# A change to a kernel

A Trainium2 kernel in Tile for eight cores. Each change is traced through the code before it is run; then its result is given, and at the end why.

## The inputs

From the reference program:

~~~python
kernel_name = 'mk_adaln_d1_jaxref_r4_8f7cc7'
_drawn_inputs = setup_float32
def setup_float32(seed: int=0):
    np.random.seed(seed)
    _w = jnp.asarray
    def _L0_attn_setup():
        import jax, jax.numpy as jnp
        import numpy as np
        import math
        DIM = 256
        H = 16
        DK = DIM // H
        SEG = 128
        NN = 2
        DIL = 4
        B, L = (2, 2048)
        def _attn(q, k, v):
            scores = jnp.einsum('bshqd,bshkd->bshqk', q, k) / math.sqrt(q.shape[-1])
            a = jax.nn.softmax(scores, axis=-1)
            return jnp.einsum('bshqk,bshkd->bshqd', a, v)
        key = jax.random.key(0)
        ks = jax.random.split(key, 9)
        scale = 1.0 / math.sqrt(DIM)
        def lin(k):
            return jax.random.normal(k, (DIM, DIM), jnp.float32) * scale
        return {'x': jax.random.normal(ks[0], (B, L, DIM), jnp.float32), 'Wq': lin(ks[1]), 'bq': jnp.zeros((DIM,), jnp.float32), 'Wk': lin(ks[2]), 'bk': jnp.zeros((DIM,), jnp.float32), 'Wv': lin(ks[3]), 'bv': jnp.zeros((DIM,), jnp.float32), 'Wo': lin(ks[4]), 'bo': jnp.zeros((DIM,), jnp.float32)}
    _L0_attn_in = _L0_attn_setup()
    def _L0_ffn_setup():
        import jax, jax.numpy as jnp
        import numpy as np
        B, N, D, E, R, K = (4, 512, 256, 8, 64, 2)
        key = jax.random.key(0)
        ks = jax.random.split(key, 5)
        scale = 0.02
        return {'x': jax.random.normal(ks[0], (B, N, D), dtype=jnp.float32), 'gate_w': jax.random.normal(ks[1], (D, E), dtype=jnp.float32) * scale, 'Wu': jax.random.normal(ks[2], (E, D, R), dtype=jnp.float32) * scale, 'Wv': jax.random.normal(ks[3], (E, D, R), dtype=jnp.float32) * scale, 'Wo': jax.random.normal(ks[4], (E, R, D), dtype=jnp.float32) * scale}
    _L0_ffn_in = _L0_ffn_setup()
    _L0_c = _w((lambda *s: np.random.randn(*s).astype(np.float32) * 0.05)(8, 256))
    _L0_wmod = _w((lambda *s: np.random.randn(*s).astype(np.float32) * 0.05)(256, 6 * 256) * 256 ** (-0.5))
    _d = {'L0_attn_x': _L0_attn_in['x'], 'L0_attn_Wq': _L0_attn_in['Wq'], 'L0_attn_bq': _L0_attn_in['bq'], 'L0_attn_Wk': _L0_attn_in['Wk'], 'L0_attn_bk': _L0_attn_in['bk'], 'L0_attn_Wv': _L0_attn_in['Wv'], 'L0_attn_bv': _L0_attn_in['bv'], 'L0_attn_Wo': _L0_attn_in['Wo'], 'L0_attn_bo': _L0_attn_in['bo'], 'L0_ffn_gate_w': _L0_ffn_in['gate_w'], 'L0_ffn_Wu': _L0_ffn_in['Wu'], 'L0_ffn_Wv': _L0_ffn_in['Wv'], 'L0_ffn_Wo': _L0_ffn_in['Wo'], 'L0_c': _L0_c, 'L0_wmod': _L0_wmod}
    _x0 = _d['L0_attn_x']
    _d['L0_attn_x'] = jax.random.normal(jax.random.fold_in(jax.random.key(0), 1), (8, 2048, 256), dtype=_x0.dtype)
    del _x0
    return _d
def setup_float32(seed=0):
    import zlib
    import numpy as np
    out = dict(_drawn_inputs(seed))
    spreads = {'L0_attn_bq': (0.0, 0.8),
     'L0_attn_bk': (0.0, 0.8),
     'L0_attn_bv': (0.0, 0.1),
     'L0_attn_bo': (0.0, 0.332)}
    factors = {'L0_ffn_gate_w': 8.0, 'L0_ffn_Wu': 8.0, 'L0_ffn_Wv': 8.0, 'L0_ffn_Wo': 8.0}
    for name, (base, spread) in spreads.items():
        noise = np.random.default_rng([zlib.crc32(name.encode()), seed]).standard_normal(out[name].shape)
        drawn = base * np.exp(spread * noise) if base else spread * noise
        out[name] = jnp.asarray(drawn.astype(out[name].dtype))
    for name, factor in factors.items():
        out[name] = (out[name] * factor).astype(out[name].dtype)
    return out
def setup_inputs():
    return {k: jnp.asarray(v).astype(jnp.bfloat16) for k, v in setup_float32(0).items()}
~~~

## The kernel

This version passes the check below. Parts that the changes do not touch are left out, as marked.

~~~python
import ml_dtypes
import numpy as np
import concourse.bass as bass
from concourse import mybir
from concourse.libnrt import (
    PhysicalAddress,
    get_dma_mask_from_physical,
    logical_to_physical_core_id,
)
BF = mybir.dt.bfloat16
F32 = mybir.dt.float32
U32, I32 = mybir.dt.uint32, mybir.dt.int32
ACT = mybir.ActivationFunctionType
ALU = mybir.AluOpType
AX = mybir.AxisListType
ENG = mybir.EngineType
ALL = ("core_a", "core_b", "hbm")
NSEG, NH, DK = 16, 16, 16
OFFS = (-2, 1, -1, 2)
EPS = 1e-5
CHUNKS = ((0, 4), (4, 4), (8, 4), (12, 2), (14, 1), (15, 1))
X2B = 3
EXP_NS = 478
RZ_MIN, RZ_MAX = 2.0 ** -57, 2.0 ** 57
PE_RATE = 1.95
def input_shard_spec():
    return {
        "L0_attn_x": (ALL, None, None),
        "L0_c": (ALL, None),
    }
def kernel(tc, ins, outs):
# ... lines 32 to 34 left out
    V, S, G, T = nc.vector, nc.scalar, nc.gpsimd, nc.tensor
# ... lines 36 to 54 left out
    cst_d = nc.inline_tensor(cst_np, "cst")
    import contextlib
    with contextlib.ExitStack() as ex:
        cp = ex.enter_context(tc.sbuf_pool(name="const", bufs=1))
        wk = ex.enter_context(tc.sbuf_pool(name="work", bufs=2))
        psS = ex.enter_context(tc.psum_pool(name="psS", bufs=4))
        psO = ex.enter_context(tc.psum_pool(name="psO", bufs=2))
        psM = ex.enter_context(tc.psum_pool(name="psM", bufs=2))
        rp = ex.enter_context(tc.tile_pool(name="rp", bufs=1, space=bass.MemoryType.DRAM))
        dr = ex.enter_context(tc.tile_pool(name="dr", bufs=2, space=bass.MemoryType.DRAM))
        def const(shape, dt, name):
            return cp.tile(shape, dt, name=name)
# ... lines 67 to 78 left out
        wof = const([128, 4, 256], BF, "wof")
        cst = const([128, 12], F32, "cst")
        idt = const([128, 2, 128], BF, "idt")
        sel = const([8, 4, 128], BF, "sel")
        gmask = const([24, 3, 8], F32, "gmask")
        ident, ident4 = idt[:, 0], idt[:, 1]
        mE, mO, epsc = cst[:, 0:1], cst[:, 1:2], cst[:, 2:3]
        iota8 = cst[:, 4:12]
        bq, bk, bv, bo_c = (bcols[:, i] for i in range(4))
        wz = const([128, 256], BF, "wz")
        G.memset(wz[:], 0.0)
        pwz = psO.tile([128, 512], F32, name="pwz", tag="O")
        def warm(n, dst=None):
            d = pwz[:, 0:256] if dst is None else dst
            for _ in range(n):
                T.matmul(d, wz[:, 0:128], wz[:, 0:d.shape[-1]], start=True, stop=True)
        warm(16)
        D = nc.sync.dma_start
        wmod_d = ins["L0_wmod"].rearrange("(k p) n -> p k n", p=128)
        def load_x(g):
            D(x_sb[:, g * 4:(g + 1) * 4, :],
              x_d[0, g * 512:(g + 1) * 512, :].rearrange("(t p) c -> p t c", p=128))
        def load_w(t, n):
            D(t[:], ins["L0_attn_" + n].rearrange("(k p) n -> p k n", p=128))
        S.dma_start(c_col[:], ins["L0_c"][0, :].rearrange("(k p) -> p k", p=128))
        S.dma_start(cst[:], cst_d[:])
        load_x(0)
        S.dma_start(wmod[:, :, 0:512], wmod_d[:, :, 0:512])
# ... lines 107 to 128 left out
        D(gmask[:], gm_d[:])
        kT = const([128, 2, 2048], BF, "kT")
        kd = const([128, 2, 19, 2, 32], BF, "kd")
        qEO = const([128, 2, NSEG, 2, 128], BF, "qEO")
        v_sb = const([128, NSEG, NH, 17], BF, "v_sb")
        VD = const([128, NSEG, 4, NH * 17], BF, "VD")
# ... lines 135 to 138 left out
        V.memset(v_sb[:, :, :, 16:17], 1.0)
        def zero_vd(eng, segs):
            for s in segs:
                eng.memset(VD[:, s], 0.0)
                for s_, g in ((0, 0), (0, 2), (1, 0), (14, 3), (15, 1), (15, 3)):
                    if s_ == s:
                        eng.memset(VDh[32 * g:32 * g + 32, s, g, :, 16:17], 1.0)
        zero_vd(G, range(6))
        ec = const([128, 2], F32, "ec")
        rc = const([128, 2], F32, "rc")
        scf = const([128, 2], F32, "scf")
        schl = const([128, 2, 2], BF, "schl")
        schf = const([128, 2, 2], F32, "schf")
        mod = const([128, 12], F32, "mod")
        ca = const([128, 2], F32, "ca")
        cb = const([128, 2], F32, "cb")
        bqkf = const([128, 2, 2], F32, "bqkf")
        bqf, bkf = bqkf[:, 0], bqkf[:, 1]
        S.activation(ec[:], c_col[:], ACT.Exp, scale=-1.0)
        V.tensor_scalar(ec[:], ec[:], 1.0, None, ALU.add)
        V.reciprocal(rc[:], ec[:])
        V.tensor_tensor(scf[:], c_col[:], rc[:], ALU.mult)
        V.tensor_copy(schl[:, :, 0], scf[:])
        V.tensor_tensor(schl[:, :, 1], scf[:], schl[:, :, 0], ALU.subtract)
        def mod_cols(j0, j1):
            pm = psM.tile([128, 512], F32, name="pm", tag="m")
            for j in range(j0, j1):
                for k in range(2):
                    T.matmul(pm[:, 2 * (j - j0):2 * (j - j0) + 2], wmod[:, k, j * 128:(j + 1) * 128], schl[:, k],
                             start=k == 0, stop=k == 1)
            V.tensor_reduce(mod[:, j0:j1], pm[:, 0:2 * (j1 - j0)].rearrange("p (j i) -> p j i", i=2), AX.X, ALU.add)
        mod_cols(0, 4)
        warm(18)
        sa, sb = mod[:, 0:2], mod[:, 6:8]
        V.tensor_scalar(ca[:], mod[:, 2:4], 1.0, None, ALU.add)
        def ln_scale(mv, n, name):
            va = wk.tile([128, n], F32, name=name + "_va")
            rs = wk.tile([128, n], F32, name=name + "_rs")
            nm = wk.tile([128, n], F32, name=name + "_nm")
            V.tensor_scalar(va[:], mv[:, :, 1], EPS, None, ALU.add)
            V.tensor_scalar(rs.bitcast(I32), va.bitcast(I32), -0.5, float(0x5F3759DF), ALU.mult, ALU.add)
            for _ in range(2):
                V.tensor_tensor(nm[:], rs[:], rs[:], ALU.mult)
                V.scalar_tensor_tensor(nm[:], nm[:], -0.5, va[:], ALU.mult, ALU.mult)
                V.scalar_tensor_tensor(rs[:], nm[:], 1.5, rs[:], ALU.add, ALU.mult)
            V.scalar_tensor_tensor(nm[:], mv[:, :, 0], -1.0, rs[:], ALU.mult, ALU.mult)
            return rs, nm
        def ln_apply(eng, src_of, n, mv, name):
            rs, nm = ln_scale(mv, n, name)
            xh = wk.tile([128, n, 256], BF, name=name + "_xh")
            for t in range(n):
                eng.tensor_scalar(xh[:, t], src_of(t), rs[:, t:t + 1], nm[:, t:t + 1], ALU.mult, ALU.add)
            return xh, rs
        def transpose_mod(xh, hT, ct, n, scale, bias, on_act=False):
            pt = psM.tile([128, n * 128], BF, name="pt", tag="m")
            for t in range(n):
                T.transpose(pt[:, t * 128:(t + 1) * 128], xh[:, t, ct * 128:(ct + 1) * 128], ident)
            if on_act:
                S.activation(hT[:, ct], pt[:], ACT.Identity, bias=bias[:, ct:ct + 1], scale=scale[:, ct:ct + 1])
            else:
                V.tensor_scalar(hT[:, ct], pt[:], scale[:, ct:ct + 1], bias[:, ct:ct + 1], ALU.mult, ALU.add)
        clk = dict(pe=0.0, act=0.0, dve=0.0, cols=0)
        def pe(cols):
            clk["pe"] += cols / PE_RATE
            clk["cols"] += cols
        slots = [0.0, 0.0]
        def dve(ns, evac=True):
            clk["dve"] = max(clk["dve"], clk["pe"] + 180) + ns
            if evac:
                slots.append(clk["dve"])
            return max(0.0, clk["dve"] + 150 - clk["pe"])
        def act_evac(ns):
            clk["act"] = max(clk["act"], clk["pe"] + 180) + ns
            slots.append(clk["act"])
        def stats1(g):
            st = wk.tile([128, 4, 6], F32, name="st1")
            mv = wk.tile([128, 4, 2], F32, name="mv1")
            for t in range(4):
                V.bn_stats(st[:, t], x_sb[:, g * 4 + t])
                V.bn_aggr(mv[:, t], st[:, t])
            return mv
        def qkv(g):
            first = g == 0
            mv = stats1(g)
            if not first:
                zero_vd(G, range(4 * g + 2, min(4 * g + 6, NSEG)))
                clk["dve"] += 1640
                yield 2500
            xh, _ = ln_apply(V if first else G, lambda t: x_sb[:, g * 4 + t], 4, mv, "l1")
            yield 5000
            hT = wk.tile([128, 2, 512], BF, name="l1_hT")
            for ct in range(2):
                transpose_mod(xh, hT, ct, 4, ca, sa, on_act=first and ct == 1)
                pe(512)
                d = dve(452)
                if first:
                    warm(5 + 3 * ct)
                if ct == 1:
                    done.add(("t", g))
                yield d if ct else 0
            if first:
                V.tensor_copy(bqkf[:], bcols[:, 0:2])
            def k_part(ct):
                cs = slice(ct * 128, ct * 128 + 128)
                pk = psM.tile([128, 512], F32, name="pk", tag="m")
                for k in range(2):
                    T.matmul(pk[:], wkk[:, k, cs], hT[:, k], start=k == 0, stop=k == 1)
                pe(1024)
                dve(658)
                sl = slice(g * 512, (g + 1) * 512)
                if first:
                    S.activation(kT[:, ct, sl], pk[:], ACT.Identity, bias=bkf[:, ct:ct + 1])
                else:
                    V.tensor_scalar(kT[:, ct, sl], pk[:], bkf[:, ct:ct + 1], None, ALU.add)
                src = kT[:, ct, sl].rearrange("p (n t) -> p n t", t=128)[:, :, 0:128:4]
                eng = V if first else G
                eng.tensor_copy(kd[:, ct, g * 4:g * 4 + 4, 1], src)
                eng.tensor_copy(kd[:, ct, g * 4 + 3:g * 4 + 7, 0], src)
            def q_part(ct):
                cs = slice(ct * 128, ct * 128 + 128)
                pq = psM.tile([128, 512], F32, name="pq", tag="m")
                for k in range(2):
                    T.matmul(pq[:], wq[:, k, cs], hT[:, k], start=k == 0, stop=k == 1)
                pe(1024)
                dve(658)
                dve(526, False)
                qt = wk.tile([128, 4, 128], BF, name="qt")
                V.tensor_scalar(qt[:], pq.rearrange("p (n t) -> p n t", t=128), bqf[:, ct:ct + 1], None, ALU.add)
                eng = V
                eng.tensor_scalar(qEO[:, ct, g * 4:g * 4 + 4, 0], qt[:], mE, None, ALU.mult)
                eng.tensor_scalar(qEO[:, ct, g * 4:g * 4 + 4, 1], qt[:], mO, None, ALU.mult)
            def v_part(t2):
                pv = psM.tile([128, 2, 256], F32, name="pv", tag="m")
                for t in range(2):
                    tt = t2 * 2 + t
                    for k in range(2):
                        T.matmul(pv[:, t], hT[:, k, tt * 128:(tt + 1) * 128], wv[:, k], start=k == 0, stop=k == 1)
                pe(1024)
                s0 = g * 4 + t2 * 2
                S.activation(v_sb[:, s0:s0 + 2, :, 0:16], pv.rearrange("p t (h d) -> p t h d", d=16), ACT.Identity)
                act_evac(478)
            k_part(0)
            yield 300
            q_part(0)
            if first:
                warm(10)
            done.add(("half", g))
            yield 300
            if not first:
                k_part(1)
                yield 300
                q_part(1)
                yield 300
            for t2 in range(2):
                v_part(t2)
                if first:
                    warm(6)
                yield 300
            for gi, off in enumerate(OFFS):
                n0 = max(g * 4, off)
                n1 = min(g * 4 + 4, NSEG + off)
                (S if first and gi % 2 else nc.sync).dma_start(VD[32 * gi:32 * gi + 32, n0 - off:n1 - off, gi, :],
                                                             v_sb[0:128:4, n0:n1].rearrange("p s h d -> p s (h d)"))
            done.add(("v", g))
            if first:
                yield 0
                k_part(1)
                yield 0
                q_part(1)
                warm(8)
            done.add(g)
            yield 300
            for t2 in range(2):
                px = psM.tile([128, 2, 2, 128], BF, name="px", tag="m")
# ... lines 313 to 315 left out
                pe(512)
                s0 = g * 4 + t2 * 2
                S.activation(xT[:, s0:s0 + 2], px[:], ACT.Identity)
                act_evac(478)
                yield 0
        done = set()
        okb = const([128, NSEG, 80], BF, "okb")
        okm = const([128, 1], F32, "okm")
# ... lines 324 to 343 left out
        WG = const([128, 2, 8], F32, "WG")
        gofs = const([128, 4, 16], F32, "gofs")
        def setup():
# ... lines 347 to 350 left out
            for k in range(2):
                for i in range(2):
                    V.tensor_scalar(scb[:, k, i], ones[:], schf[:, k, i:i + 1], None, ALU.mult)
            mod_cols(4, 12)
            V.tensor_scalar(cb[:], mod[:, 8:10], 1.0, None, ALU.add)
            yield dve(700) + 200
            for i, col in enumerate((512, 1280)):
                pg = psM.tile([128, 256], F32, name="pg", tag="m")
# ... lines 359 to 362 left out
                g1 = wk.tile([128, 256], F32, name="g1", bufs=1)
                g2 = wk.tile([128, 256], F32, name="g2", bufs=1)
                g3 = wk.tile([128, 256], F32, name="g3", bufs=1)
# ... lines 366 to 383 left out
            pb = psM.tile([128, 256], F32, name="pb", tag="m")
# ... lines 385 to 392 left out
            pc = psM.tile([128, 64], F32, name="pc", tag="m")
# ... lines 394 to 401 left out
            pw2 = psM.tile([128, 2, 2, 128], BF, name="pw2", tag="m")
# ... lines 403 to 407 left out
            pwg = psM.tile([128, 2, 16], F32, name="pwg", tag="m")
# ... lines 409 to 414 left out
            gsg = wk.tile([128, 2], F32, name="gsg", bufs=1)
            gac = wk.tile([128, 2], F32, name="gac", bufs=1)
            V.tensor_scalar(gsg[:], mod[:, 4:6], 0.0, 2.0, ALU.is_ge, ALU.mult)
            V.tensor_scalar(gac[:], mod[:, 4:6], 0.25, None, ALU.max)
            V.scalar_tensor_tensor(gac[:], mod[:, 4:6], -1.0, gac[:], ALU.mult, ALU.max)
            V.scalar_tensor_tensor(gac[:], gsg[:], 1.0, gac[:], ALU.subtract, ALU.mult)
            yield dve(700) + 200
            pbc = psM.tile([128, 64], F32, name="pbc", tag="m")
# ... lines 423 to 426 left out
            bcol = wk.tile([128, 2, 3], F32, name="bcol", bufs=1)
            V.tensor_copy(bcol[:, :, 1], pbc[:, 0:2])
            V.tensor_tensor(bcol[:, :, 0], bcol[:, :, 1], bvf[:, 1], ALU.add)
            V.tensor_scalar(bcol[:, :, 1], bcol[:, :, 1], 0.25, None, ALU.mult)
            V.tensor_tensor(bcol[:, :, 0:2], bcol[:, :, 0:2], gac.unsqueeze(2).to_broadcast([128, 2, 2]), ALU.mult)
            V.tensor_copy(bcol[:, :, 2], sb)
            bhl = wk.tile([128, 2, 2, 3], BF, name="bhl", bufs=1)
# ... lines 434 to 436 left out
            pg6 = psM.tile([128, 64], F32, name="pg6", tag="m")
            for k in range(2):
                T.matmul(pg6[0:24, 0:6], Gx[:, k], bhl[:, k].rearrange("p i v -> p (i v)"), start=k == 0, stop=k == 1)
            e3 = wk.tile([24, 3], F32, name="e3", bufs=1)
            V.tensor_reduce(e3[:], pg6[0:24, 0:6].rearrange("p (i v) -> p v i", i=2), AX.X, ALU.add)
            r3 = wk.tile([24, 2, 3, 8], BF, name="r3", bufs=1)
            rf = wk.tile([24, 3, 8], F32, name="rf", bufs=1)
# ... lines 444 to 447 left out
            pgc = psM.tile([128, 64], F32, name="pgc", tag="m")
            for i in range(2):
                T.matmul(pgc[:, 0:24], ones[0:24, :], r3[:, i].rearrange("p v e -> p (v e)"), start=i == 0, stop=i == 1)
            go = wk.tile([128, 24], F32, name="go", bufs=1)
# ... lines 452 to 454 left out
            V.tensor_copy(gofs[:, 3, 0:8], go[:, 16:24])
            done.add("setup")
            yield dve(700) + 200
        def scores(s, ct, rg):
            Sp = psS.tile([128, 2, 256], F32, name="Sp", tag="S")
            rows = slice(32 * rg, 32 * rg + 32)
            q = qEO[rows, ct, s].rearrange("p e t -> p (e t)")
            T.matmul(Sp[:, 0], kT[rows, ct, s * 128:(s + 1) * 128], q, start=True, stop=True)
            T.matmul(Sp[:, 1], kd[rows, ct, s + 1:s + 3].rearrange("p a b t -> p (a b t)"), q,
                     start=True, stop=True)
            return Sp
        def probs(Sp):
            P = wk.tile([128, 2, 2, 128], BF, name="P", bufs=6)
            S.activation(P.rearrange("p c e t -> p (c e t)"), Sp.rearrange("p c t -> p (c t)"), ACT.Exp, scale=0.25)
            return P
        def values(O, s, ct, half, r, P):
            for e in range(2):
                j = 2 * r + e
                h = ct * 8 + half * 4 + j
                T.matmul(O[:, j * 85:j * 85 + 17], P[:, 0, e], v_sb[:, s, h, :], start=True, stop=True)
                T.matmul(O[:, j * 85 + 17:j * 85 + 85], P[:, 1, e],
                         VD[:, s, :, h * 17:(h + 1) * 17], start=True, stop=True)
        def check_z(s):
            z = rzs.pop(s).rearrange("p u g -> p (u g)")
            zc = wk.tile([128, 80], F32, name="zc")
            G.tensor_scalar(zc[:], z, RZ_MIN, RZ_MAX, ALU.max, ALU.min)
            G.tensor_tensor(zc[:], zc[:], z, ALU.subtract)
            G.tensor_scalar(okb[:, s], zc[:], 0.0, None, ALU.is_equal)
        def normalize(O, rz, ct, half, On):
            V.reciprocal(rz, O[:, 0:340].rearrange("p (g d) -> p g d", d=17)[:, :, 16])
            h0 = (ct * 8 + half * 4) * 16
            V.tensor_tensor(
                On[:, :, h0:h0 + 64].rearrange("p g (j d) -> p j g d", d=16),
                O[:, 0:340].rearrange("p (j g d) -> p j g d", j=4, d=17)[:, :, :, 0:16],
                rz.rearrange("p (j g) -> p j g", j=4).unsqueeze(3).to_broadcast([128, 4, 5, 16]),
                ALU.mult)
        def seg_post(s, On, ch):
            while "setup" not in done:
                yield 1000
            t = s - ch["s0"]
            nv = sum(0 <= s + o < NSEG for o in OFFS)
            xb = wk.tile([128, 256], F32, name="xb")
            G.tensor_tensor(xb[:], x_sb[:, s], brow[nv][:], ALU.add)
            pa = psM.tile([128, 2, 128], F32, name="pa", tag="m")
            aT = wk.tile([128, 2, 128], BF, name="aT")
            for ct in range(2):
                for gi in range(5):
                    T.matmul(pa[:, ct], On[:, gi, ct * 128:(ct + 1) * 128], ident if gi == 0 else ident4,
                             start=gi == 0, stop=gi == 4)
                pe(640)
            V.tensor_copy(aT[:], pa[:])
            yield dve(331)
            py = psM.tile([128, 272], F32, name="py", tag="m")
            for ct in range(2):
                T.matmul(py[:], aT[:, ct], wo2[:, ct], start=ct == 0, stop=False)
            for ct in range(2):
                T.matmul(py[:, 256:272], xT[:, s, ct], Gx[:, ct, 0:16], start=False, stop=ct == 1)
            V.tensor_tensor(ch["x2"][:, t], py[:, 0:256], xb[:], ALU.add)
            V.tensor_tensor(ch["Lg"][:, t], py[:, 256:272], gofs[:, nv - 2], ALU.add)
            st = wk.tile([128, 6], F32, name="st2")
            V.bn_stats(st[:], ch["x2"][:, t])
            V.bn_aggr(ch["mv"][:, t], st[:])
            pe(600)
            dve(420)
            dve(410, False)
            yield 0
            if t == ch["n"] - 1:
                ch["ready"] = True
                if "out" not in ch:
                    add(ffn(ch), 3)
        def ffn(ch):
            while "out" not in ch and (pre or 2 <= ch["i"] < 4 and not CH[ch["i"] - 2].get("fin")):
                yield 300
            pre.append(ch)
            yield from ffn_pre(ch)
            pre.clear()
            if not ch["last"]:
                yield 4000
            n = ch["n"]
            ot = wk.tile([128, n, 256], BF, name="ot")
            for t0 in range(0, n, 2):
                yield from ffn_up(ch, t0, min(2, n - t0))
                yield from ffn_down(ch, t0, min(2, n - t0), ot)
            if "out" in ch:
                D(ch["out"][ch["s0"] * 128:(ch["s0"] + n) * 128, :].rearrange("(t p) c -> p t c", p=128), ot[:])
            else:
                send(ch, ot)
            ch["fin"] = True
            yield 0
        pre = []
        def ffn_pre(ch):
            n, x2, last = ch["n"], ch["x2"], ch["last"]
            E = V if last else G
            yield 1200
            xh, rs = ln_apply(E, lambda t: x2[:, t], n, ch["mv"], "l2")
            Lg = ch["Lg"]
            L = wk.tile([128, n, 8], F32, name="L")
# ... lines 552 to 554 left out
            m8 = wk.tile([128, n, 8], F32, name="m8")
            i8 = wk.tile([128, n, 8], U32, name="i8")
            for t in range(n):
                V.max(m8[:, t], L[:, t])
                V.max_index(i8[:, t], m8[:, t], L[:, t])
            fi = wk.tile([128, n, 2], F32, name="fi")
            V.tensor_copy(fi[:], i8[:, :, 0:2])
            w01 = wk.tile([128, 2, n], F32, name="w01")
            dd = wk.tile([128, n], F32, name="dd")
            V.tensor_tensor(dd[:], m8[:, :, 1], m8[:, :, 0], ALU.subtract)
            clk["dve"] += 350 + 155 * n
            if not last:
                yield 1500 + 1000 * n
            hT = wk.tile([128, 2, n * 128], BF, name="l2_hT" + ch["own"], bufs=1 if ch["own"] else 2)
            ch["hT"] = hT
            for ct in range(2):
                transpose_mod(xh, hT, ct, n, cb, sb)
                pe(n * 128)
                d = dve(113 * n + 100)
                yield d if ct else 0
            S.activation(dd[:], dd[:], ACT.Exp)
            V.tensor_scalar(w01[:, 1], dd[:], 1.0, None, ALU.add)
            V.reciprocal(w01[:, 0], w01[:, 1])
            V.tensor_tensor(w01[:, 1], w01[:, 0], dd[:], ALU.mult)
            wsel = wk.tile([128, 2, n, 8], F32, name="wsel")
# ... lines 580 to 584 left out
            wg = wk.tile([128, n, 8], BF, name="wg")
            E.tensor_tensor(wg[:], wsel[:, 0], wsel[:, 1], ALU.add)
            clk["dve"] += 400
            if not last:
                yield 3000
            pw = psM.tile([8, n * 128], BF, name="pw", tag="m")
            for t in range(n):
                T.transpose(pw[:, t * 128:(t + 1) * 128], wg[:, t], ident)
            wT = wk.tile([8, n * 128], BF, name="wT" + ch["own"], bufs=1 if ch["own"] else 2)
            ch["wT"] = wT
            V.tensor_copy(wT[:], pw[:])
            wb = wk.tile([128, 4, n * 128], BF, name="wb" + ch["own"], bufs=1 if ch["own"] else 2)
            ch["wb"] = wb
            pe(n * 128)
            yield dve(331)
            if last:
                for t in range(n):
                    pwb = psM.tile([128, 4, 128], F32, name="pwb", tag="m")
                    for m in range(4):
                        T.matmul(pwb[:, m], sel[:, m], wT[:, t * 128:(t + 1) * 128], start=True, stop=True)
                    pe(512)
                    act_evac(478)
                    S.activation(wb[:, :, t * 128:(t + 1) * 128], pwb[:], ACT.Identity)
                    yield 0
            else:
                wd = dr.tile([8, n * 128], BF, name="wd")
                D(wd[:], wT[:])
                for e in range(2):
                    D(wb[e * 64:(e + 1) * 64],
                      wd.rearrange("(m e) t -> e m t", e=2)[e].partition_broadcast(64))
        def ffn_up(ch, t0, nt):
            hT, wb = ch["hT"], ch["wb"]
            sT = wk.tile([128, 4, 256], BF, name="sT")
            ch["sT"] = sT
            w = nt * 128
            cs = slice(t0 * 128, t0 * 128 + w)
            for m in range(4):
                pu = psM.tile([128, 2, 256], F32, name="pu", tag="m")
                for i, wt in enumerate((wu, wvf)):
                    for k in range(2):
                        T.matmul(pu[:, i, 0:w], wt[:, k, 2 * m:2 * m + 2].rearrange("p e r -> p (e r)"),
                                 hT[:, k, cs], start=k == 0, stop=k == 1)
                th = wk.tile([128, 256], F32, name="th")
                S.activation(th[:, 0:w], pu[:, 0, 0:w], ACT.Tanh, scale=0.5)
                a = wk.tile([128, 256], BF, name="sa")
                b = wk.tile([128, 256], BF, name="sb")
                pe(4 * w)
                V.scalar_tensor_tensor(a[:, 0:w], th[:, 0:w], 1.0, pu[:, 0, 0:w], ALU.add, ALU.mult)
                V.tensor_tensor(b[:, 0:w], a[:, 0:w], pu[:, 1, 0:w], ALU.mult)
                (G if m % 2 and not ch["last"] else V).tensor_tensor(sT[:, m, 0:w], b[:, 0:w], wb[:, m, cs], ALU.mult)
                clk["act"] = max(clk["act"], clk["pe"] + 180) + 20 + w
                clk["dve"] = max(clk["dve"], clk["act"] + 100) + 2.7 * w
                slots.append(clk["dve"])
                yield 0
        def ffn_down(ch, t0, nt, ot):
            for t in range(nt):
                po = psM.tile([128, 256], F32, name="po", tag="m")
                for m in range(4):
                    T.matmul(po[:], ch["sT"][:, m, t * 128:(t + 1) * 128], wof2[:, m], start=m == 0, stop=m == 3)
                pe(1024)
                dve(335)
                V.tensor_tensor(ot[:, t0 + t], po[:], ch["x2"][:, t0 + t], ALU.add)
                yield 0
        def out_view(b0, b1, s0, n):
            return out[b0:b1, s0 * 128:(s0 + n) * 128, :].rearrange("b (t p) c -> p b t c", p=128)
        def gather(rs, rv, src, own, peers, dst):
            for arm in tc.SwitchCoreId([ENG.Pool], n=128):
# ... lines 652 to 655 left out
                if r == 0:
# ... lines 657 to 662 left out
                    G.dma_start(peers, rv[1:8])
                else:
                    pa = PhysicalAddress.from_phys(root, node_id=arm.node_id_4)
                    cc.remote_dma(dst(rv[r]), src, remote_sem=rs, pid=pa.pnc, routing_id=pa.rid,
                                  dma_engine_mask=get_dma_mask_from_physical(me, root))
        def send(ch, ot):
            s0, n = ch["s0"], ch["n"]
            gather(cc.sems[ch["i"]], ch["recv"], ot[:], (out_view(0, 1, s0, n), ot[:].unsqueeze(1)),
                   out[1:8, s0 * 128:(s0 + n) * 128, :], lambda t: t.rearrange("(t p) c -> p t c", p=128))
        def send_all(otF):
            gather(cc.sems[len(CH) + 1], recvF, otF[:], (out[0], otF[:]), out[1:8], lambda t: t)
        CH = []
        for i, (s0, n) in enumerate(CHUNKS):
            CH.append(dict(i=i, s0=s0, n=n, last=i == len(CHUNKS) - 1, ready=False,
                           own=str(i) if i >= 4 else "",
                           recv=rp.tile([8, n * 128, 256], BF, name=f"recv{i}"),
                           Lg=const([128, n, 16], F32, f"Lg{i}"),
                           mv=const([128, n, 2], F32, f"mv2_{i}")))
        by_seg = {c["s0"] + t: c for c in CH for t in range(c["n"])}
        recvF = rp.tile([8, NSEG * 128, 256], BF, name="recvF")
        shared = [c["recv"][:] for c in CH] + [recvF[:], fall[:]]
        cc = ex.enter_context(tc.collective(replica_groups=[list(range(8))],
                                            shared_outs=shared, sems=len(CH) + 2))
        cc.wait_entry_barrier(synchronizes=shared)
        sched = contextlib.ExitStack()
        sched.enter_context(tc.manual_schedule(engines={ENG.Activation, ENG.PE}))
        tasks = []
        def add(gen, prio, delay=0.0):
            tasks.append([clk["pe"] + delay, gen, prio])
            tasks.sort(key=lambda t: t[2])
        def step(now=None):
            if now is not None and slots[-2] + 60 > now:
                return False
            for tk in list(tasks):
                if now is None or tk[0] <= now:
                    try:
                        d = next(tk[1])
                        tk[0] = clk["pe"] + d
                        return True
                    except StopIteration:
                        tasks.remove(tk)
            return False
        def fill(until):
            while clk["pe"] < until:
                if not step(clk["pe"]):
                    clk["pe"] = min(clk["pe"] + 80, until)
        def drain(until=lambda: not tasks):
            for _ in range(2000):
                if until():
                    return
                if not step(clk["pe"]):
                    clk["pe"] += 50
            raise RuntimeError("the task list made no progress")
        def run(gen):
            for _ in gen:
                pass
# ... lines 719 to 723 left out
        next(q1)
        while ("half", 0) not in done:
            next(q0)
        UNITS = [(s, ct, half) for s in range(NSEG) for ct in range(2) for half in range(2)]
        Sps = {}
        def run_flags():
            V.tensor_reduce(okm[:], okb.rearrange("p s g -> p (s g)"), AX.X, ALU.min)
            pf = psM.tile([128, 2], F32, name="pf", tag="m")
            T.matmul(pf[:, 0:1], onesf[:], okm[:], start=True, stop=True)
            V.tensor_copy(fl[:], pf[:, 0:1])
            cc.remote_dma_broadcast_einops(fall[:], fl[:], remote_sem=cc.sems[len(CH)], repeat="R p f -> S p R f")
        def do_scores(u):
            s, ct, half = UNITS[u]
            if ct == 1 and s == 0:
                drain(lambda: 0 in done)
            if s % 4 == 2 and s < 14:
                drain(lambda: s // 4 + 1 in done)
            Sps[u] = [scores(s, ct, 2 * half + r) for r in range(2)]
            pe(512)
            clk["s"] = clk["pe"]
        do_scores(0)
        clk["act"] = clk["pe"] + 300
        while ("v", 0) not in done:
            next(q0)
        add(q0, 1)
        add(q1, 1)
        add(setup(), 2)
        On, rzs = {}, {}
        pend = None
        o_done = [0.0, 0.0]
        def finish(u):
            s, ct, half, O, P = pend
            values(O, s, ct, half, 1, P)
            pe(320)
            normalize(O, rzs[s][:, 2 * ct + half], ct, half, On[s])
            clk["dve"] = max(clk["dve"], clk["pe"] + 200) + 500
            o_done.append(clk["dve"])
            if (ct, half) == (1, 1):
                check_z(s)
                add(seg_post(s, On.pop(s), by_seg[s]), 0, max(0.0, clk["dve"] + 200 - clk["pe"]))
        for u, (s, ct, half) in enumerate(UNITS):
            if (ct, half) == (0, 0):
                On[s] = wk.tile([128, 5, 256], BF, name="On", bufs=4)
                rzs[s] = wk.tile([128, 4, 20], F32, name="rzs", bufs=2)
                if s == by_seg[s]["s0"]:
                    c = by_seg[s]
                    c["x2"] = wk.tile([128, c["n"], 256], F32, name="x2" + c["own"], bufs=1 if c["own"] else X2B)
                if s in (2, 6):
                    add(qkv(s // 4 + 2), 1)
            if u == 14:
                drain(lambda: "setup" in done)
            clk["act"] = max(clk["act"], clk["s"] + 100)
            Pa = probs(Sps[u][0])
            clk["act"] += EXP_NS
            a_done = clk["act"]
            Pc = probs(Sps[u][1])
            clk["act"] += EXP_NS
            b_done = clk["act"]
            if pend is not None:
                finish(u)
            if u + 1 < len(UNITS):
                do_scores(u + 1)
            fill(max(a_done + 180, o_done[-2 if u > 1 else -1] + 150))
            if u == 0:
                while ("t", 1) not in done:
                    if step(clk["pe"]):
                        warm(4)
                    else:
                        clk["pe"] += 100
            Ot = psO.tile([128, 512], F32, name="O", tag="O")
            values(Ot, s, ct, half, 0, Pa)
            pe(320)
            pend = (s, ct, half, Ot, Pc)
            fill(b_done + 150)
        finish(len(UNITS))
        drain(lambda: CH[-1]["ready"])
        run_flags()
        drain()
        cc.wait_inc(cc.sems[len(CH)], 16, acquire=[fall[:]])
        V.tensor_reduce(fmin[:, 0:1], fall.rearrange("p r f -> p (r f)"), AX.X, ALU.min)
        V.tensor_scalar(flag[:], fmin[0:1, 0:1], 127.5, None, ALU.is_lt)
        sched.close()
        def probs_max(s, ct, rg):
            rows = slice(32 * rg, 32 * rg + 32)
            P = wk.tile([128, 2, 2, 128], BF, name="P", bufs=6)
            Sm = psS.tile([128, 2, 256], F32, name="Sm", tag="S")
            for e in range(2):
                q = qEO[rows, ct, s, e]
                T.matmul(Sm[:, e, 0:128], q, kT[rows, ct, s * 128:(s + 1) * 128], start=True, stop=True)
                T.matmul(Sm[:, e, 128:256], q, kd[rows, ct, s + 1:s + 3].rearrange("p a b t -> p (a b t)"),
                         start=True, stop=True)
            mx = wk.tile([128, 2, 5], F32, name="mx")
            V.tensor_reduce(mx[:, :, 0], Sm[:, :, 0:128], AX.X, ALU.max)
            V.tensor_reduce(mx[:, :, 1:5], Sm[:, :, 128:256].rearrange("p e (g t) -> p e g t", t=32), AX.X, ALU.max)
            Sd = wk.tile([128, 2, 256], F32, name="Sd", tag="l1_xh")
            V.tensor_tensor(Sd[:, :, 0:128], Sm[:, :, 0:128], mx[:, :, 0:1].to_broadcast([128, 2, 128]), ALU.subtract)
# ... lines 820 to 822 left out
            Pq = wk.tile([128, 2, 256], BF, name="Pq", tag="qt")
            S.activation(Pq[:], Sd[:], ACT.Exp, scale=0.25)
            pt = psM.tile([128, 2, 2, 128], BF, name="ptP", tag="m")
            for e in range(2):
# ... lines 827 to 831 left out
        with tc.If(fv != 0):
            otF = rp.tile([NSEG * 128, 256], BF, name="otF")
            for ch in CH:
                ch["x2"] = wk.tile([128, ch["n"], 256], F32, name="x2" + ch["own"], bufs=1 if ch["own"] else X2B)
                ch["last"] = True
                ch["out"] = otF
                for s in range(ch["s0"], ch["s0"] + ch["n"]):
                    Os = wk.tile([128, 5, 256], BF, name="On", bufs=4)
                    rzr = wk.tile([128, 4, 20], F32, name="rzs", bufs=2)
                    for ct in range(2):
                        for half in range(2):
                            Ot = psO.tile([128, 512], F32, name="O", tag="O")
# ... lines 844 to 846 left out
                    run(seg_post(s, Os, ch))
                run(ffn(ch))
            send_all(otF)
~~~

## The check

Each version is built for the chip and then run in the instruction-level simulator with its race detector on. The run must end, and the outputs must be finite and agree with the reference within bounds. A version can fail by a data race, a semaphore race, a deadlock, NaN or inf, wrong values, a read of memory that it has not written, or a refusal by the build. The simulator fills memory that was never written with NaN and refuses most reads of bytes that still belong to an earlier tile. Tile gives a tile its slot at its first write; tiles of one tag take their slots in the order in which the code first writes them, while other ready work may be reordered; a deadlock over slots is found when the kernel is built.

## Change 1, to the kernel above

~~~diff
--- before.py
+++ after.py
@@ -153,6 +153,7 @@
         ca = const([128, 2], F32, "ca")
         cb = const([128, 2], F32, "cb")
         bqkf = const([128, 2, 2], F32, "bqkf")
+        bqm = const([128, 2, 2], F32, "bqm")
         bqf, bkf = bqkf[:, 0], bqkf[:, 1]
         S.activation(ec[:], c_col[:], ACT.Exp, scale=-1.0)
         V.tensor_scalar(ec[:], ec[:], 1.0, None, ALU.add)
@@ -198,9 +199,11 @@
             else:
                 V.tensor_scalar(hT[:, ct], pt[:], scale[:, ct:ct + 1], bias[:, ct:ct + 1], ALU.mult, ALU.add)
         clk = dict(pe=0.0, act=0.0, dve=0.0, cols=0)
-        def pe(cols):
-            clk["pe"] += cols / PE_RATE
-            clk["cols"] += cols
+        tick = {}
+        def pe(cols, weight=None):
+            n = int(clk["pe"] / 3413)
+            tick[n] = tick.get(n, 0) + (cols if weight is None else weight)
+            clk["pe"] += cols / (1.95 if n < 3 or tick.get(n - 1, 0) >= 3060 else 1.2)
         slots = [0.0, 0.0]
         def dve(ns, evac=True):
             clk["dve"] = max(clk["dve"], clk["pe"] + 180) + ns
@@ -222,7 +225,7 @@
             mv = stats1(g)
             if not first:
                 zero_vd(G, range(4 * g + 2, min(4 * g + 6, NSEG)))
-                clk["dve"] += 1640
+                dve(2300, False)
                 yield 2500
             xh, _ = ln_apply(V if first else G, lambda t: x_sb[:, g * 4 + t], 4, mv, "l1")
             yield 5000
@@ -238,18 +241,17 @@
                 yield d if ct else 0
             if first:
                 V.tensor_copy(bqkf[:], bcols[:, 0:2])
+                for ct in range(2):
+                    V.tensor_scalar(bqm[:, ct], cst[:, 0:2], bqf[:, ct:ct + 1], None, ALU.mult)
             def k_part(ct):
                 cs = slice(ct * 128, ct * 128 + 128)
                 pk = psM.tile([128, 512], F32, name="pk", tag="m")
                 for k in range(2):
                     T.matmul(pk[:], wkk[:, k, cs], hT[:, k], start=k == 0, stop=k == 1)
                 pe(1024)
-                dve(658)
+                act_evac(571)
                 sl = slice(g * 512, (g + 1) * 512)
-                if first:
-                    S.activation(kT[:, ct, sl], pk[:], ACT.Identity, bias=bkf[:, ct:ct + 1])
-                else:
-                    V.tensor_scalar(kT[:, ct, sl], pk[:], bkf[:, ct:ct + 1], None, ALU.add)
+                S.activation(kT[:, ct, sl], pk[:], ACT.Identity, bias=bkf[:, ct:ct + 1])
                 src = kT[:, ct, sl].rearrange("p (n t) -> p n t", t=128)[:, :, 0:128:4]
                 eng = V if first else G
                 eng.tensor_copy(kd[:, ct, g * 4:g * 4 + 4, 1], src)
@@ -260,13 +262,18 @@
                 for k in range(2):
                     T.matmul(pq[:], wq[:, k, cs], hT[:, k], start=k == 0, stop=k == 1)
                 pe(1024)
-                dve(658)
-                dve(526, False)
-                qt = wk.tile([128, 4, 128], BF, name="qt")
-                V.tensor_scalar(qt[:], pq.rearrange("p (n t) -> p n t", t=128), bqf[:, ct:ct + 1], None, ALU.add)
-                eng = V
-                eng.tensor_scalar(qEO[:, ct, g * 4:g * 4 + 4, 0], qt[:], mE, None, ALU.mult)
-                eng.tensor_scalar(qEO[:, ct, g * 4:g * 4 + 4, 1], qt[:], mO, None, ALU.mult)
+                if first:
+                    dve(658)
+                    dve(526, False)
+                    qt = wk.tile([128, 4, 128], BF, name="qt")
+                    V.tensor_scalar(qt[:], pq.rearrange("p (n t) -> p n t", t=128), bqf[:, ct:ct + 1], None, ALU.add)
+                    V.tensor_scalar(qEO[:, ct, g * 4:g * 4 + 4, 0], qt[:], mE, None, ALU.mult)
+                    V.tensor_scalar(qEO[:, ct, g * 4:g * 4 + 4, 1], qt[:], mO, None, ALU.mult)
+                else:
+                    act_evac(1142)
+                    for e in range(2):
+                        S.activation(qEO[:, ct, g * 4:g * 4 + 4, e], pq.rearrange("p (n t) -> p n t", t=128),
+                                     ACT.Identity, bias=bqm[:, ct, e:e + 1], scale=cst[:, e:e + 1])
             def v_part(t2):
                 pv = psM.tile([128, 2, 256], F32, name="pv", tag="m")
                 for t in range(2):
@@ -502,8 +509,9 @@
                     T.matmul(pa[:, ct], On[:, gi, ct * 128:(ct + 1) * 128], ident if gi == 0 else ident4,
                              start=gi == 0, stop=gi == 4)
                 pe(640)
-            V.tensor_copy(aT[:], pa[:])
-            yield dve(331)
+            S.activation(aT[:], pa[:], ACT.Identity)
+            act_evac(265)
+            yield max(0.0, clk["act"] + 150 - clk["pe"])
             py = psM.tile([128, 272], F32, name="py", tag="m")
             for ct in range(2):
                 T.matmul(py[:], aT[:, ct], wo2[:, ct], start=ct == 0, stop=False)
@@ -521,13 +529,15 @@
             if t == ch["n"] - 1:
                 ch["ready"] = True
                 if "out" not in ch:
-                    add(ffn(ch), 3)
+                    add(ffn(ch), 1)
         def ffn(ch):
             while "out" not in ch and (pre or 2 <= ch["i"] < 4 and not CH[ch["i"] - 2].get("fin")):
                 yield 300
             pre.append(ch)
             yield from ffn_pre(ch)
             pre.clear()
+            if ch is CH[-1] and "out" not in ch:
+                run_flags()
             if not ch["last"]:
                 yield 4000
             n = ch["n"]
@@ -562,7 +572,7 @@
             w01 = wk.tile([128, 2, n], F32, name="w01")
             dd = wk.tile([128, n], F32, name="dd")
             V.tensor_tensor(dd[:], m8[:, :, 1], m8[:, :, 0], ALU.subtract)
-            clk["dve"] += 350 + 155 * n
+            clk["dve"] += 1000 + 155 * n
             if not last:
                 yield 1500 + 1000 * n
             hT = wk.tile([128, 2, n * 128], BF, name="l2_hT" + ch["own"], bufs=1 if ch["own"] else 2)
@@ -631,9 +641,9 @@
                 pe(4 * w)
                 V.scalar_tensor_tensor(a[:, 0:w], th[:, 0:w], 1.0, pu[:, 0, 0:w], ALU.add, ALU.mult)
                 V.tensor_tensor(b[:, 0:w], a[:, 0:w], pu[:, 1, 0:w], ALU.mult)
-                (G if m % 2 and not ch["last"] else V).tensor_tensor(sT[:, m, 0:w], b[:, 0:w], wb[:, m, cs], ALU.mult)
+                (V if ch["last"] else G).tensor_tensor(sT[:, m, 0:w], b[:, 0:w], wb[:, m, cs], ALU.mult)
                 clk["act"] = max(clk["act"], clk["pe"] + 180) + 20 + w
-                clk["dve"] = max(clk["dve"], clk["act"] + 100) + 2.7 * w
+                clk["dve"] = max(clk["dve"], clk["act"] + 100) + 2.4 * w
                 slots.append(clk["dve"])
                 yield 0
         def ffn_down(ch, t0, nt, ot):
@@ -689,13 +699,16 @@
         tasks = []
         def add(gen, prio, delay=0.0):
             tasks.append([clk["pe"] + delay, gen, prio])
-            tasks.sort(key=lambda t: t[2])
+            tasks.sort(key=lambda t: t[2] > 0)
         def step(now=None):
             if now is not None and slots[-2] + 60 > now:
                 return False
             for tk in list(tasks):
                 if now is None or tk[0] <= now:
                     try:
+                        if tk[2]:
+                            tasks.remove(tk)
+                            tasks.append(tk)
                         d = next(tk[1])
                         tk[0] = clk["pe"] + d
                         return True
@@ -739,7 +752,7 @@
             if s % 4 == 2 and s < 14:
                 drain(lambda: s // 4 + 1 in done)
             Sps[u] = [scores(s, ct, 2 * half + r) for r in range(2)]
-            pe(512)
+            pe(512, 256)
             clk["s"] = clk["pe"]
         do_scores(0)
         clk["act"] = clk["pe"] + 300
@@ -747,16 +760,16 @@
             next(q0)
         add(q0, 1)
         add(q1, 1)
-        add(setup(), 2)
+        add(setup(), 1)
         On, rzs = {}, {}
         pend = None
         o_done = [0.0, 0.0]
         def finish(u):
             s, ct, half, O, P = pend
             values(O, s, ct, half, 1, P)
-            pe(320)
+            pe(320, 170)
             normalize(O, rzs[s][:, 2 * ct + half], ct, half, On[s])
-            clk["dve"] = max(clk["dve"], clk["pe"] + 200) + 500
+            clk["dve"] = max(clk["dve"], clk["pe"] + 200) + 592
             o_done.append(clk["dve"])
             if (ct, half) == (1, 1):
                 check_z(s)
@@ -768,7 +781,7 @@
                 if s == by_seg[s]["s0"]:
                     c = by_seg[s]
                     c["x2"] = wk.tile([128, c["n"], 256], F32, name="x2" + c["own"], bufs=1 if c["own"] else X2B)
-                if s in (2, 6):
+                if s in (1, 5):
                     add(qkv(s // 4 + 2), 1)
             if u == 14:
                 drain(lambda: "setup" in done)
@@ -792,12 +805,11 @@
                         clk["pe"] += 100
             Ot = psO.tile([128, 512], F32, name="O", tag="O")
             values(Ot, s, ct, half, 0, Pa)
-            pe(320)
+            pe(320, 170)
             pend = (s, ct, half, Ot, Pc)
             fill(b_done + 150)
         finish(len(UNITS))
         drain(lambda: CH[-1]["ready"])
-        run_flags()
         drain()
         cc.wait_inc(cc.sems[len(CH)], 16, acquire=[fall[:]])
         V.tensor_reduce(fmin[:, 0:1], fall.rearrange("p r f -> p (r f)"), AX.X, ALU.min)
~~~

### Trace

1. Hunks in order.
 - `bqm` const [128,2,2] F32: 16 bytes of data per partition, a slot padded to 32.
 - `pe` gets `weight` and a `tick` dictionary: planning clock only.
 - `dve(2300, False)` replaces a bump: planning clock.
 - `bqm` is written from `cst[:, 0:2]` and `bqf` in group 0.
 - `k_part` evacuates `pk` (psM "m") by ScalarE always.
 - `q_part` for g > 0: two ScalarE activations, psM to `qEO`; tag `qt` only for g = 0.
 - `seg_post`: `aT` from `pa` by ScalarE.
 - `ffn` priority 3 to 1; `run_flags()` moves into `ffn` of the last chunk.
 - `sT` products all on G unless `last`.
 - `add`/`step`: priority 0 first, the rest round robin; `setup` priority 1.
 - `qkv` 2 and 3 are added at s = 1 and 5. Clock constants change.
 - The old `run_flags()` call goes.

2. Who writes `bqm` before it is read? `V.tensor_scalar(bqm[:, ct], cst[:, 0:2], bqf[:, ct:ct + 1], ...)` follows `V.tensor_copy(bqkf[:], bcols[:, 0:2])` in q0, before `("half", 0)`. q1 has had only its first two `next` by then, which stop at `yield 2500` and `yield 5000`. So `bqm` and `bkf` are traced before any g > 0 reader. Both operands are [128,2], and the per-partition scalar is F32.

3. Values of `qEO`. `mE` is `cst[:, 0:1]` and `mO` is `cst[:, 1:2]`. Old: (pq + bq) rounded to bf16, times the mask. New: cst[e] * pq + cst[e] * bq. With 0/1 masks these agree. The Trainium skill, ScalarE page, gives `func(scale * in + bias)` with [128,1] pointer operands. The source is PSUM F32, the target SBUF bf16, and both shapes are [128,4,128]. Legal and equal in value.

4. `kT` and `aT`. `kT` gets the same Identity plus bias that g = 0 already used; the `kd` copies still follow in the same function. `aT` has shape [128,2,128] like `pa`. ScalarE is in the manually scheduled set, so can it wait on itself? Each of these activations reads matmuls traced just before it, and releases a psM tile for later tiles only. No backward edge is made through psM.

5. Does `step` lose or duplicate a task? A task with priority above 0 is removed, appended, then advanced. On StopIteration `tasks.remove(tk)` finds it once. The loop walks a copy. `add` inside `next` sorts stably by `t[2] > 0`, so `seg_post` stays in front and rotation is kept.

6. Round robin over q0, q1, q2 with `l1_hT` at two slots. `do_scores(2)` drains until 0 is in `done`, so all k, q, v matmuls on q0's hT are traced before s = 1. q2 is added at u = 4 and waits 2500 + 5000 ns on the clock before transposes. Even if they interleave, q1 and q2 hold two slots and q0's is released. q3 joins at s = 5, after group 1 was drained at s = 2; group 2 is drained at s = 6. Two at most.

7. `VD` zeroing moved earlier. q2 clears segments 10..13; q1's DMAs reach at most n = 7 with off = -2, segment 9; q0's reach 5. q3 clears 14 and 15, and q2's DMAs reach 13. No clear lands on a written block. `kd` ranges are untouched.

8. `xT[:, s]` before `seg_post(s)`? The px steps come after `done.add(g)`. For g = 0, `done` holds 0 by unit 2 and `seg_post(0)` waits for `"setup"`, a chain of yields each carrying at least 200 + 700. Both get equal turns, and q0 needs two more steps. For g = 1..3, group g is drained at s = 4g - 2, at least two whole segments before `seg_post(4g)`, eight units each with fill time. The px writes precede the read in trace order.

9. psM (two slots): is a tile held across a yield? Printed bodies allocate, fill and evacuate before yielding: pk, pq, pv, pa, py, pu, po, pwb. Lines of setup are left out, so nothing is claimed of them; its printed pm, pg6 and pbc are used before the next printed yield.

10. `sT` has two slots and lives from `ffn_up` into `ffn_down`. Can three ffn tasks hold it, with the oldest one's down matmuls later on the ordered PE? The gate `2 <= ch["i"] < 4 and not CH[ch["i"] - 2].get("fin")` bars chunk 2 beside 0 and 3 beside 1. Pairs 0/1, 1/2, 2/3 fit two slots. A four-segment chunk takes its second `sT` only after its first has been read. Chunks 4 and 5 have no such gate.

11. The tail by the planning clock. `pre` serialises `ffn_pre`. Chunk 3's up starts 4000 ns after its pre clears. Chunk 4's pre then needs about 1200 + 2500 + 3000 plus steps, and chunk 5's pre needs 1200 and more. So chunk 5's up begins about 8 us after chunk 3's pre, some 4 us after chunk 3's up began; chunk 3 has six steps of about 0.6 to 0.8 us. Chunk 4's up begins 4000 ns after its own pre, about 11 us after chunk 3's pre cleared, when chunk 3 should be through. A jam needs all three live and several up steps of the third before the first's down. Chunk 2's twelve steps begin one pre earlier, 8 us or so before chunk 3's. Margin exists but is not proved. `ot` (two slots) follows the same count.

12. `x2` has three slots for chunks 0..3. Chunk 3's first write is in `seg_post(12)`, near u = 53. Chunk 0 is added near u = 20 and its delays sum to about 15 us, so its ups run from about u = 35; chunk 1 reaches its ups only near u = 48. Twelve steps in some 18 units, each unit allowing about one or more, shared with seg_post and q3. If chunk 0 were late, one blocked `py` leaves a psM slot; a jam needs segment 13's `py` as well. Tight, but slack of another segment remains.

13. `On` has four slots: `On[4]` is first written in the finish at u = 17; `seg_post(0)` must have read `On[0]`. `drain` at u = 14 forces setup. seg_post polls every 1000 ns and leads the list, with nearly three units left. `l2_hT`, `wT`, `wb` for chunks 0..3 are covered by the fin gate; 4 and 5 own theirs.

14. `run_flags` in the last ffn. Is every `okb` column written? `check_z(15)` is traced in `finish(64)` before `seg_post(15)` is added, which itself adds this ffn. `drain()` then runs all tasks before `cc.wait_inc(cc.sems[len(CH)], 16, ...)`. The `"out" not in ch` test keeps the fallback from a second broadcast. It uses its own semaphore; every core traces the same order. gather's arms are partly left out.

15. G takes all `sT` products unless `last`: SBUF bf16 operands `b` and `wb`, no PSUM. Tile orders the V write of `b` before it. The `tick` clock at 1.2 still advances; drain's 2000 trips at 50 ns give 100 us, beyond any printed delay.

16. Weighing. Data, operands and coverage close. The riskiest new access is the interleaved `sT` and `x2` slot use under round robin, a possible deadlock. The gate on `CH[ch["i"] - 2].get("fin")` closes it for the `sT` of chunks 0..3, and the `pre` serialisation with its delays closes it in estimate for 4 and 5. The forecast is that the version passes, with a slot deadlock as the chief remaining risk.

Verdict before the run: it passes the check (chance of passing: 80 in 100).

### Result

The version deadlocked.

~~~text
concourse.bass_interp.DeadlockException: Deadlock detected!
Tile xb_1897 (needed by I-1898, InstTensorTensor from kernel.py::504) is waiting for a slot of tag 'xb' (without tag= or offset=, a tile's tag is its name) of pool 'work' (bufs=2); all of that tag's slots are held by xb_1857, xb_1872.
Tile On_1778 (needed by I-1814, InstTensorTensor from kernel.py::493) is waiting for a slot of tag 'On' (without tag= or offset=, a tile's tag is its name) of pool 'work' (bufs=4); all of that tag's slots are held by On_1299, On_1501, On_1597, On_1687.
Tile O_1842 (needed by I-1843, InstMatmult from kernel.py::481) is waiting for a slot of tag 'O' (without tag= or offset=, a tile's tag is its name) of pool 'psO' (bufs=2); all of that tag's slots are held by O_1800, O_1821.
If the tiles on a line above must be live at the same time, raise bufs= for their tag or give some of them another tag.
Core 0, ins I-1844, InstMatmult from kernel.py::482 deadlocked waiting for instruction I-1843, InstMatmult from kernel.py::481 to start in instruction I-1844
Core 0, ins I-1845, InstMatmult from kernel.py::481 deadlocked waiting for instruction I-1844, InstMatmult from kernel.py::482 to start in instruction I-1845
Core 0, ins I-1845, InstMatmult from kernel.py::481 deadlocked waiting for instruction I-1843, InstMatmult from kernel.py::481 to start in instruction I-1845
Core 0, ins I-1846, InstMatmult from kernel.py::482 deadlocked waiting for instruction I-1844, InstMatmult from kernel.py::482 to start in instruction I-1846
Core 0, ins I-1846, InstMatmult from kernel.py::482 deadlocked waiting for instruction I-1843, InstMatmult from kernel.py::481 to start in instruction I-1846
Core 0, ins I-1851, InstMatmult from kernel.py::481 deadlocked waiting for instruction I-1846, InstMatmult from kernel.py::482 to start in instruction I-1851
Core 0, ins I-1851, InstMatmult from kernel.py::481 deadlocked waiting for instruction I-1843, InstMatmult from kernel.py::481 to start in instruction I-1851
[cut]
~~~

## Trying a fix

On_1778 waits in normalize (I-1814), so its O tile stays held and O_1842 stops I-1843 on ordered PE. The posts that would free On are traced only from xb_1857 on. Tile numbers rise by only 90, 91 over the last two segments: likely no task ran there. The new `pe` explains it. Cold, a unit costs (512 + 320 + 320) / 1.2 = 960 ns; two probs take 956. Both `fill` targets are then already past, so no `step` runs. Unit weight 256 + 170 + 170 stays near 2120 per 3413 ns, below 3060, so the plan stays cold. The 1.2 line sets this off. A repair must trace one step per unit and post s - 4 before On is reused. Chunk 3's `x2` and late `sT` tiles rest on the same clock estimates and need real conditions. The message is cut.

~~~diff
--- before.py
+++ after.py
@@ -526,4 +526,5 @@
             dve(420)
             dve(410, False)
+            done.add(("post", s))
             yield 0
             if t == ch["n"] - 1:
@@ -541,4 +542,6 @@
             if not ch["last"]:
                 yield 4000
+            while "out" not in ch and ch["i"] >= 2 and not CH[ch["i"] - 2].get("fin"):
+                yield 300
             n = ch["n"]
             ot = wk.tile([128, n, 256], BF, name="ot")
@@ -777,4 +780,8 @@
         for u, (s, ct, half) in enumerate(UNITS):
             if (ct, half) == (0, 0):
+                if s >= 4:
+                    drain(lambda: ("post", s - 4) in done)
+                if s == by_seg[s]["s0"] and by_seg[s]["i"] == X2B:
+                    drain(lambda: CH[0].get("fin"))
                 On[s] = wk.tile([128, 5, 256], BF, name="On", bufs=4)
                 rzs[s] = wk.tile([128, 4, 20], F32, name="rzs", bufs=2)
@@ -809,4 +816,5 @@
             pend = (s, ct, half, Ot, Pc)
             fill(b_done + 150)
+            step(clk["pe"])
         finish(len(UNITS))
         drain(lambda: CH[-1]["ready"])
~~~

Post s - 4 is now traced before segment s can normalize, so On and then O find slots whatever the clock says. Chunk 0 ends before chunk 3 takes `x2`, and at most two chunks hold `sT`. No new tile is added. The awaited tasks depend only on work already traced. Left over are drain's 2000 trips, and a psM or aT cycle in left-out lines or in a burst of posts, now kept shorter. A pass is more likely than not. Chance of passing: 72 in 100.

The patched version passed the check.

The run confirms that the patched version builds and passes; it was not run on a chip. The patch cures the fault for the check. It gives up letting chunks 4 and 5 start their ups before chunks 2 and 3 end. "A repair must trace one step per unit" is false: the new `step(clk["pe"])` can return False at its gate, and the drains force the order. No hunk was tested alone.

## Why change 1 failed

The deciding rule comes from code and message: on ordered PE, where the reader that frees a slot runs there or waits for work there, this work must be traced before any PE instruction that waits for that slot, directly or through another tile. Nothing traced forced `seg_post(s - 4)` first; only the planning clock placed it. At the old rate of 1.95 the same unit costs 591 ns of PE, which leaves 365 of the 956 for tasks. That room came from the clock, not from a traced condition.

On a chip. The build stops while the instructions are being ordered, so no program exists and nothing reaches a chip.

The trace in hindsight. Step 13 named the right tag and then closed it falsely: "seg_post polls every 1000 ns and leads the list, with nearly three units left". It assumed that leading the list means being traced. It also tested only `On[4]` against `seg_post(0)`, while every later segment needs the same order. `step` returns False for every priority when `slots[-2] + 60 > now`, and `fill` calls it only while `clk["pe"] < until`. `drain` at u = 14 stops as soon as `setup` is done, so it forces no `seg_post`.

Step 15 let the 1.2 rate pass as harmless. Step 5 checked the list handling but skipped the gate. Step 8 rests on the same unproved room, "eight units each with fill time".

Step 12 left `x2` "tight", and its "each unit allowing about one or more" is false once the clock is cold, since a unit can then allow no step at all. The patched version adds a drain for it; whether it was a second fault is not shown by any run. Step 16 called the fin gate closing, but that gate does not order segments against `On`.

To carry over. When a change alters the cost model or task order that decides trace order on a manually scheduled engine, find for each slot tag whose freeing reader runs on that engine, or waits for work there, a traced condition that puts this work before the first instruction of the engine that waits for the slot, directly or through another tile. Where only clock estimates do it, recompute the fill room per unit under the new rates and the gate in `step`.
